# A change to a kernel

A Trainium2 kernel in Tile. Each change is traced through the code before it is run; then its result is given, and at the end why.

## The inputs

The reference program's inputs, by name, type and shape:

~~~text
x: float32 [64, 128, 128]
ctx_1024: float32 [64, 77, 128]
L0_xattn_norm1_w: float32 [128]
L0_xattn_norm1_b: float32 [128]
L0_xattn_norm2_w: float32 [128]
L0_xattn_norm2_b: float32 [128]
L0_xattn_norm3_w: float32 [128]
L0_xattn_norm3_b: float32 [128]
L0_xattn_gamma1: float32 [128]
L0_xattn_gamma2: float32 [128]
L0_xattn_fc1_w: float32 [4, 128]
L0_xattn_fc1_b: float32 [4]
L0_xattn_fc2_w: float32 [128, 4]
L0_xattn_fc2_b: float32 [128]
L1_xattn_gamma: float32 [128]
L1_xattn_beta: float32 [128]
L2_xattn_sa_ln_g: float32 [128]
L2_xattn_sa_ln_b: float32 [128]
L2_xattn_sa_in_w: float32 [384, 128]
L2_xattn_sa_in_b: float32 [384]
L2_xattn_sa_out_w: float32 [128, 128]
L2_xattn_sa_out_b: float32 [128]
L2_xattn_ca_q_ln_g: float32 [128]
L2_xattn_ca_q_ln_b: float32 [128]
L2_xattn_ca_kv_ln_g: float32 [128]
L2_xattn_ca_kv_ln_b: float32 [128]
L2_xattn_ca_in_w: float32 [384, 128]
L2_xattn_ca_in_b: float32 [384]
L2_xattn_ca_out_w: float32 [128, 128]
L2_xattn_ca_out_b: float32 [128]
L2_xattn_moe_ln_g: float32 [128]
L2_xattn_moe_ln_b: float32 [128]
L2_xattn_router_w: float32 [8, 128]
L2_xattn_router_b: float32 [8]
L2_xattn_e_fc1_w: float32 [8, 512, 128]
L2_xattn_e_fc1_b: float32 [8, 512]
L2_xattn_e_fc2_w: float32 [8, 128, 512]
L2_xattn_e_fc2_b: float32 [8, 128]
L3_xattn_Wq_s: float32 [16, 128, 8]
L3_xattn_bq_s: float32 [16, 8]
L3_xattn_Wk_s: float32 [16, 128, 8]
L3_xattn_bk_s: float32 [16, 8]
L3_xattn_Wv_s: float32 [16, 128, 8]
L3_xattn_bv_s: float32 [16, 8]
L3_xattn_Wo_s: float32 [128, 128]
L3_xattn_bo_s: float32 [128]
L3_xattn_Wq_c: float32 [16, 128, 8]
L3_xattn_bq_c: float32 [16, 8]
L3_xattn_Wk_c: float32 [16, 128, 8]
L3_xattn_bk_c: float32 [16, 8]
L3_xattn_Wv_c: float32 [16, 128, 8]
L3_xattn_bv_c: float32 [16, 8]
L3_xattn_Wo_c: float32 [128, 128]
L3_xattn_bo_c: float32 [128]
L3_xattn_W1: float32 [128, 512]
L3_xattn_b1: float32 [512]
L3_xattn_W2: float32 [512, 128]
L3_xattn_b2: float32 [128]
L3_xattn_g1: float32 [128]
L3_xattn_be1: float32 [128]
L3_xattn_g2: float32 [128]
L3_xattn_be2: float32 [128]
L3_xattn_g3: float32 [128]
L3_xattn_be3: float32 [128]
~~~

## The kernel

This version passes the check below.

~~~python
from contextlib import ExitStack
import concourse.bass as bass
import concourse.tile as tile
from concourse import mybir
from concourse._compat import with_exitstack
from concourse.masks import make_causal_mask, make_identity
F32 = mybir.dt.float32
BF16 = mybir.dt.bfloat16
AF = mybir.ActivationFunctionType
ALU = mybir.AluOpType
AX = mybir.AxisListType
PSUM = bass.MemoryType.PSUM
P = 128
NH = 16
DH = 8
NJ = 4
B = 64
SK = 77
NB = 4
NE = 8
NC = 4
SG = 2
NCOL = SG * NB
NT = (2 * P * NCOL + NE * (P - 1)) // P
NL = 3
EPS = 1e-5
MASKED = -1e30
MATS = [
    "2s_q", "2s_k", "2s_v", "2s_o", "2c_q", "2c_k", "2c_v", "2c_o",
    "3s_q", "3s_k", "3s_v", "3s_o", "3c_q", "3c_k", "3c_v", "3c_o",
]
COLS = [
    "n1_w", "n1_b", "n2_w", "n2_b", "sa_g", "sa_b", "caq_g", "caq_b", "cakv_g", "cakv_b",
    "moe_g", "moe_b", "2s_bq", "2s_bk", "2c_bq", "2c_bk", "3s_bq", "3s_bk", "3c_bq", "3c_bk", "fc1_b",
    "n3_w", "n3_b",
]
ROWS = [
    "n2_w", "n2_b", "n3_w", "n3_b", "gamma1", "gamma2", "fc2_b", "l1_g", "l1_b",
    "2s_bv", "2s_bo", "2c_bv", "2c_bo", "3s_bv", "3s_bo", "3c_bv", "3c_bo",
    "ff_b2", "g1", "be1", "g2", "be2", "g3", "be3",
]
def bc(ap, axis, n):
    ap = ap.unsqueeze(axis)
    shape = list(ap.shape)
    shape[axis] = n
    return ap.to_broadcast(shape)
def interleave(*gens):
    gens = [g for g in gens if g is not None]
    while gens:
        for g in list(gens):
            if next(g, "end") == "end":
                gens.remove(g)
@with_exitstack
def tile_xattn_chain(
    ctx: ExitStack,
    tc: tile.TileContext,
    x: bass.AP,
    context: bass.AP,
    mats: bass.AP,
    cols: bass.AP,
    rows: bass.AP,
    fc1: bass.AP,
    fc2: bass.AP,
    router: bass.AP,
    router_b: bass.AP,
    moe_w1: bass.AP,
    moe_b1: bass.AP,
    moe_w2: bass.AP,
    moe_b2: bass.AP,
    ff_w1: bass.AP,
    ff_b1: bass.AP,
    ff_w2: bass.AP,
    out: bass.AP,
):
    nc = tc.nc
    V, S, G, T = nc.vector, nc.scalar, nc.gpsimd, nc.tensor
    const = ctx.enter_context(tc.tile_pool(name="const", bufs=1))
    io = ctx.enter_context(tc.tile_pool(name="io", bufs=2))
    keep = ctx.enter_context(tc.tile_pool(name="keep", bufs=2))
    work = ctx.enter_context(tc.tile_pool(name="work", bufs=2))
    attn = ctx.enter_context(tc.tile_pool(name="attn", bufs=3))
    small = ctx.enter_context(tc.tile_pool(name="small", bufs=4))
    sets = ctx.enter_context(tc.tile_pool(name="sets", bufs=2))
    dram = ctx.enter_context(tc.tile_pool(name="dram", bufs=1, space=bass.MemoryType.DRAM))
    ps1 = ctx.enter_context(tc.tile_pool(name="ps1", bufs=3, space=PSUM))
    pso = ctx.enter_context(tc.tile_pool(name="pso", bufs=1, space=PSUM))
    ps4 = ctx.enter_context(tc.tile_pool(name="ps4", bufs=1, space=PSUM))
    def bank():
        return ps1.tile([P, 512], F32, tag="bank", name="bank")
    def banks():
        return ps4.tile([P, 4, 512], F32, tag="banks", name="banks")
    def load(t):
        X = io.tile([P, NB, P], F32, tag="X", name="X")
        nc.sync.dma_start(out=X, in_=x[t * NB : (t + 1) * NB].rearrange("b q d -> q b d"))
        C = io.tile([SK, NB, P + 1], F32, tag="C", name="C")
        nc.sync.dma_start(out=C[:, :, 0:P], in_=context[t * NB : (t + 1) * NB].rearrange("b q d -> q b d"))
        V.memset(C[:, :, P : P + 1], 1.0)
        return {"t": t, "X": X, "C": C}
    states = [load(0)]
    col_sb = const.tile([P, len(COLS)], F32, name="col_sb")
    nc.scalar.dma_start(out=col_sb, in_=cols)
    row_sb = const.tile([P, len(ROWS), P], F32, name="row_sb")
    nc.scalar.dma_start(out=row_sb, in_=rows.rearrange("r d -> (r d)").partition_broadcast(P))
    fc1_sb = const.tile([P, 4], F32, name="fc1_sb")
    nc.scalar.dma_start(out=fc1_sb, in_=fc1)
    fc2_sb = const.tile([4, P], F32, name="fc2_sb")
    nc.scalar.dma_start(out=fc2_sb, in_=fc2)
    mat_sb = const.tile([P, len(MATS), P], F32, name="mat_sb")
    nc.scalar.dma_start(out=mat_sb, in_=mats.rearrange("m p d -> p m d"))
    router_sb = const.tile([P, NE], F32, name="router_sb")
    nc.scalar.dma_start(out=router_sb, in_=router)
    router_b_sb = const.tile([P, NE], F32, name="router_b_sb")
    nc.scalar.dma_start(out=router_b_sb, in_=router_b.partition_broadcast(P))
    moe_b1_sb = const.tile([P, NE, NC], F32, name="moe_b1_sb")
    nc.scalar.dma_start(out=moe_b1_sb.rearrange("p e c -> p (e c)"), in_=moe_b1)
    moe_b2_sb = const.tile([NE, P], F32, name="moe_b2_sb")
    nc.scalar.dma_start(out=moe_b2_sb, in_=moe_b2)
    ff_b1_sb = const.tile([P, NC], F32, name="ff_b1_sb")
    nc.scalar.dma_start(out=ff_b1_sb, in_=ff_b1)
    ff_w1_sb = const.tile([P, 512], F32, name="ff_w1_sb")
    nc.scalar.dma_start(out=ff_w1_sb, in_=ff_w1)
    ff_w2_sb = const.tile([P, NC, P], F32, name="ff_w2_sb")
    nc.scalar.dma_start(out=ff_w2_sb, in_=ff_w2)
    col = {n: col_sb[:, i : i + 1] for i, n in enumerate(COLS)}
    row = {n: row_sb[:, i, :] for i, n in enumerate(ROWS)}
    mat = {n: mat_sb[:, i, :] for i, n in enumerate(MATS)}
    ident = const.tile([P, P], F32, name="ident")
    make_identity(nc, ident)
    ident16 = const.tile([P, P], BF16, name="ident16")
    V.tensor_copy(ident16, ident)
    byf = const.tile([P, 4], F32, name="byf")
    byf_ps = bank()
    for k, n_ in enumerate(("g1", "be1", "g2", "be2")):
        T.transpose(byf_ps[:, k * P : (k + 1) * P], row[n_], ident)
        V.tensor_copy(byf[:, k : k + 1], byf_ps[:, k * P : k * P + 1])
        col[n_] = byf[:, k : k + 1]
    for n_, m_ in (("be1", "3c_bo"), ("be2", "ff_b2")):
        V.tensor_tensor(row[n_], row[n_], row[m_], ALU.add)
    hmask = const.tile([P, NJ], F32, name="hmask")
    V.tensor_reduce(hmask, ident.rearrange("p (g j d) -> p j g d", j=NJ, d=DH), AX.XY, ALU.add)
    kbias = {}
    for n in ("2s", "2c", "3s", "3c"):
        kb = const.tile([P, NJ], F32, name=f"kb_{n}")
        V.tensor_scalar(kb, hmask, col[f"{n}_bk"], None, ALU.mult)
        kbias[n] = kb
    causal = const.tile([P, P], F32, name="causal")
    make_causal_mask(nc, causal, MASKED)
    causal16 = const.tile([P, NJ, P], BF16, name="causal16")
    V.tensor_copy(causal16, bc(causal, 1, NJ))
    jmask = const.tile([P, NJ], F32, name="jmask")
    V.tensor_reduce(jmask, ident.rearrange("p (r j) -> p j r", j=NJ), AX.X, ALU.add)
    mhalf = const.tile([P, NB], F32, name="mhalf")
    V.memset(mhalf, -0.5)
    below = const.tile([P, NE, NE], F32, name="below")
    V.memset(below, 0.0)
    for e in range(1, NE):
        V.memset(below[:, e, 0:e], 1.0)
    upto = const.tile([P, NE, NE], F32, name="upto")
    V.memset(upto, 0.0)
    for e in range(NE):
        V.memset(upto[:, e, 0 : e + 1], 1.0)
    ones = const.tile([P, P], F32, name="ones")
    V.memset(ones, 1.0)
    ones16 = const.tile([P, P], BF16, name="ones16")
    V.tensor_copy(ones16, ones)
    earlier = const.tile([P, P], BF16, name="earlier")
    V.tensor_scalar(earlier, causal, 0.0, None, ALU.is_lt)
    iota_i = const.tile([P, NT + 2], mybir.dt.int32, name="iota_i")
    G.iota(iota_i[:, 0:NT], [[1, NT]], base=0, channel_multiplier=0)
    G.iota(iota_i[:, NT : NT + 1], [[1, 1]], base=0, channel_multiplier=1)
    iota_f = const.tile([P, NT + 2], F32, name="iota_f")
    V.tensor_copy(iota_f[:, 0 : NT + 1], iota_i[:, 0 : NT + 1])
    tile_no, part_no, quarter_no = iota_f[:, 0:NT], iota_f[:, NT : NT + 1], iota_f[:, NT + 1 : NT + 2]
    for k in range(4):
        rows_k = slice(32 * k, 32 * k + 32)
        V.tensor_scalar(quarter_no[rows_k], part_no[rows_k], -32.0 * k, None, ALU.add)
    tile_rows = const.tile([P, NCOL], F32, name="tile_rows")
    V.tensor_scalar(tile_rows, tile_no[:, :NCOL], float(P), None, ALU.mult)
    b1s = const.tile([96, P], BF16, name="b1s")
    b1_ps = bank()
    T.transpose(b1_ps[:32, :P], moe_b1_sb.rearrange("p e c -> p (e c)"), ident)
    rest = work.tile([32, P], F32, tag="e2", name="rest", bufs=1)
    V.tensor_copy(b1s[0:32], b1_ps[:32, :P])
    V.tensor_tensor(rest, b1_ps[:32, :P], b1s[0:32], ALU.subtract)
    part16 = work.tile([32, P], BF16, tag="e1", name="part16", bufs=1)
    V.tensor_copy(part16, rest)
    V.tensor_copy(b1s[32:64], part16)
    V.tensor_tensor(rest, rest, part16, ALU.subtract)
    V.tensor_copy(b1s[64:96], rest)
    for c in range(1, NC):
        V.scalar_tensor_tensor(quarter_no, jmask[:, c : c + 1], -float(c), quarter_no, ALU.mult, ALU.add)
    V.tensor_scalar(quarter_no, quarter_no, 0.25, None, ALU.mult)
    sums = []
    for i in range(2):
        b = const.tile([P, NCOL // 2 + NCOL, NE], F32, name=f"sums{i}")
        V.memset(b[:, 0 : NCOL // 2, :], 0.0)
        sums.append(b)
    n_sets = x.shape[0] // NCOL
    sent, answered = [], []
    zero = work.tile([P, NL, P], F32, tag="ye", name="zero", bufs=2)
    V.memset(zero, 0.0)
    for i in range(n_sets):
        sent.append(dram.tile([NT * P, P], F32, name=f"sent{i}"))
        answered.append(dram.tile([NT * P, P], F32, name=f"answered{i}"))
        for k in range(0, NT, NL):
            nl = min(NL, NT - k)
            nc.sync.dma_start(
                out=sent[i][k * P : (k + nl) * P].rearrange("(a p) d -> p a d", p=P), in_=zero[:, :nl]
            )
    n = x.shape[0] // NB
    later_x = [dram.tile([P, NB * P], F32, name=f"later_x{t}") for t in range(n)]
    later_c = [dram.tile([P, NB * SK], F32, name=f"later_c{t}") for t in range(n)]
    vpads = []
    for i in range(2):
        vp = const.tile([P, NB, NH // 2, 64], F32, name=f"vpad{i}")
        V.memset(vp, 0.0)
        for at in (DH, 48 + DH):
            V.memset(vp[:, :, :, at : at + 1], 1.0)
        vpads.append(vp)
    recent = {}
    def normalize(src, p=P, pool=work, tag="xh", bufs=None):
        st = small.tile([P, NB, 6], F32, tag="st", name="st")
        mv = small.tile([P, NB, 2], F32, tag="mv", name="mv")
        for b in range(NB):
            V.bn_stats(st[:p, b, :], src[:, b, :])
        for b in range(NB):
            V.bn_aggr(mv[:p, b, :], st[:p, b, :])
        ve = small.tile([P, NB], F32, tag="ve", name="ve")
        V.tensor_scalar(ve[:p], mv[:p, :, 1], EPS, None, ALU.add)
        rs = small.tile([P, NB], F32, tag="rs", name="rs")
        G.tensor_tensor(rs[:p], ve[:p], mhalf[:p], ALU.pow)
        xh = pool.tile([P, NB, P], F32, tag=tag, name=tag, bufs=bufs)
        for b in range(NB):
            V.tensor_scalar(
                xh[:p, b, :], src[:, b, :], mv[:p, b, 0:1], rs[:p, b : b + 1], ALU.subtract, ALU.mult
            )
        return xh[:p]
    def affine(dst, xh, g, b, last=V):
        V.tensor_tensor(dst, xh, bc(row[g], 1, NB), ALU.mult)
        last.tensor_tensor(dst, dst, bc(row[b], 1, NB), ALU.add)
    def transposed(src, p=P):
        ps = bank()
        for b in range(NB):
            T.transpose(ps[:, b * p : (b + 1) * p], src[:, b, :], ident[:p, :p])
        return ps[:, : NB * p]
    def affine_t(xh, g, b, p=P, **where):
        pool, tag = where.get("pool", work), where.get("tag", "tT")
        dst = pool.tile([P, NB * p], F32, tag=tag, name=tag, bufs=where.get("bufs"))
        S.activation(dst, transposed(xh, p), AF.Identity, bias=col[b], scale=col[g])
        return dst
    def copy_t(src, p=P, **where):
        pool, tag = where.get("pool", work), where.get("tag", "tT")
        dst = pool.tile([P, NB * p], F32, tag=tag, name=tag, bufs=where.get("bufs"))
        S.copy(dst, transposed(src, p))
        return dst
    def softmax1(ps, nk, scale):
        m = small.tile([P, NB], F32, tag="m1", name="m1")
        V.tensor_reduce(m, ps, AX.X, ALU.max)
        pr = work.tile([P, NB, nk], F32, tag="pr", name="pr", bufs=1)
        V.tensor_tensor(pr, ps, bc(m, 2, nk), ALU.subtract)
        S.activation(pr, pr, AF.Exp, scale=scale)
        s = small.tile([P, NB], F32, tag="s1", name="s1")
        V.tensor_reduce(s, pr, AX.X, ALU.add)
        r = small.tile([P, NB], F32, tag="r1", name="r1")
        V.reciprocal(r, s)
        return pr, r
    def probs_t(pr, nk):
        ps = bank()
        for b in range(NB):
            T.transpose(ps[:nk, b * P : (b + 1) * P], pr[:, b, :], ident)
        pt = work.tile([P, NB, P], F32, tag="pt", name="pt", bufs=1)
        S.copy(pt[:nk].rearrange("k b q -> k (b q)"), ps[:nk])
        return pt[:nk]
    def mha(n, lane, qT, kT, nk, resid, dst, is_causal=False):
        ps = bank()
        T.matmul(ps, lhsT=mat[f"{n}_q"], rhs=qT, start=True, stop=True)
        QT = work.tile([P, NB, P], F32, tag="QT", name="QT")
        S.activation(QT.rearrange("p b q -> p (b q)"), ps, AF.Identity, bias=col[f"{n}_bq"])
        ps = bank()
        T.matmul(ps[:, : NB * nk], lhsT=mat[f"{n}_k"], rhs=kT, start=True, stop=True)
        KX = work.tile([P, NJ, NB, P], F32, tag="KX", name="KX")
        src = ps[:, : NB * nk].rearrange("p (b k) -> p b k", b=NB)
        for j in range(2):
            V.tensor_scalar(
                KX[:, j, :, :nk], src, hmask[:, j : j + 1], kbias[n][:, j : j + 1], ALU.mult, ALU.add
            )
        for j in range(2, NJ):
            S.activation(
                KX[:, j, :, :nk], src, AF.Identity, bias=kbias[n][:, j : j + 1], scale=hmask[:, j : j + 1]
            )
        ps = bank()
        for b in range(NB):
            T.matmul(
                ps[:nk, b * P : (b + 1) * P], lhsT=kT[:, b * nk : (b + 1) * nk], rhs=mat[f"{n}_v"],
                start=True, stop=True,
            )
        vp = vpads[lane]
        for k, at in enumerate((0, 48)):
            V.tensor_tensor(
                vp[:nk, :, :, at : at + DH],
                ps[:nk].rearrange("k (b h i d) -> k b h i d", b=NB, i=2, d=DH)[:, :, :, k],
                bc(row[f"{n}_bv"][:nk], 1, NB).rearrange("k b (h i d) -> k b h i d", i=2, d=DH)[:, :, :, k],
                ALU.add,
            )
        if resid is not None:
            G.tensor_tensor(dst, resid, bc(row[f"{n}_bo"], 1, NB), ALU.add)
        yield
        O = work.tile([P, NB, P], F32, tag="O", name="O")
        def softmax(b):
            sc = banks()
            if is_causal:
                for g in range(4):
                    T.matmul(
                        sc[:, g, :], lhsT=ident16, rhs=causal16.rearrange("p j k -> p (j k)"),
                        start=True, stop=False,
                    )
            for g in range(4):
                part = slice(32 * g, 32 * g + 32)
                T.matmul(
                    sc[:, g, : NJ * nk].rearrange("q (j k) -> q j k", j=NJ),
                    lhsT=QT[part, b, :], rhs=KX[part, :, b, :nk],
                    start=not is_causal, stop=True,
                )
            halves = []
            for half in range(2):
                scores = sc[:, 2 * half : 2 * half + 2, : NJ * nk].rearrange("q i (j k) -> q i j k", j=NJ)
                m = small.tile([P, 2, NJ], F32, tag="m", name="m")
                recent["max"] = V.tensor_reduce(m, scores, AX.X, ALU.max)
                pr = attn.tile([P, 2, NJ, nk], F32, tag="pr", name="pr", bufs=4)
                V.tensor_tensor(pr, scores, bc(m, 3, nk), ALU.subtract)
                S.activation(pr, pr, AF.Exp, scale=DH**-0.5)
                halves.append(pr)
            return halves
        def turned(pr):
            pT = attn.tile([P, 2, NJ, P], F32, tag="pT", name="pT")
            for i in range(2):
                pt = bank()
                for j in range(NJ):
                    T.transpose(pt[:nk, j * P : (j + 1) * P], pr[:, i, j, :], ident)
                S.copy(pT[:nk, i].rearrange("k j q -> k (j q)"), pt[:nk])
            return pT
        def weighted(b, half, pT, po):
            for k in range(2):
                for g in range(4):
                    T.matmul(
                        po[32 * g : 32 * g + 32, half * P : half * P + P],
                        lhsT=vp[:nk, b, 4 * half + g, 32 * k : 32 * k + 32], rhs=pT[:nk, g // 2, g % 2 * 2 + k, :],
                        start=k == 0, stop=k == 1,
                    )
        def divided(b, po):
            oT = work.tile([P, 2, P], F32, tag="oT", name="oT")
            S.copy(oT.rearrange("p r q -> p (r q)"), po)
            on = bank()
            for r in range(2):
                T.transpose(on[:, r * P : (r + 1) * P], oT[:, r, :], ident)
            heads = on[:, 0 : 2 * P].rearrange("q (h c) -> q h c", c=16)
            rs = small.tile([P, NH], F32, tag="rs16", name="rs16")
            V.reciprocal(rs, heads[:, :, DH])
            V.tensor_tensor(
                O[:, b, :].rearrange("q (h d) -> q h d", d=DH), heads[:, :, 0:DH], bc(rs, 2, DH), ALU.mult
            )
        probs, turns = {}, {}
        for i in range(NB + 2):
            if i < NB:
                probs[i] = softmax(i)
            if i >= 2:
                po = pso.tile([P, 2 * P], F32, tag="po", name="po")
            if 0 <= i - 1 < NB:
                halves = probs.pop(i - 1)
                turns[i - 1, 0] = turned(halves[0])
            if i >= 2:
                weighted(i - 2, 0, turns.pop((i - 2, 0)), po)
            if 0 <= i - 1 < NB:
                turns[i - 1, 1] = turned(halves[1])
            if i >= 2:
                weighted(i - 2, 1, turns.pop((i - 2, 1)), po)
                divided(i - 2, po)
            yield
        OT = copy_t(O)
        ps = bank()
        for b in range(NB):
            T.matmul(
                ps[:, b * P : (b + 1) * P], lhsT=OT[:, b * P : (b + 1) * P], rhs=mat[f"{n}_o"],
                start=True, stop=True,
            )
        V.tensor_tensor(dst, dst, ps.rearrange("q (b d) -> q b d", b=NB), ALU.add)
        yield
    def stream(name="xr"):
        return keep.tile([P, NB, P], F32, tag="xr", name=name, bufs=6)
    def front(st):
        X, C = st["X"], st["C"]
        Cx = C[:, :, 0:P]
        ch = normalize(Cx, SK)
        cps = transposed(ch, SK)
        nXT = work.tile([P, NB * SK], F32, tag="nXT", name="nXT", bufs=1)
        S.activation(nXT, cps, AF.Identity, bias=col["n1_b"], scale=col["n1_w"])
        kvT = work.tile([P, NB * SK], F32, tag="kvT", name="kvT", bufs=2)
        S.activation(kvT, cps, AF.Identity, bias=col["cakv_b"], scale=col["cakv_g"])
        CT = copy_t(Cx, SK, tag="CT", bufs=1)
        nc.sync.dma_start(out=later_c[st["t"]], in_=CT)
        ps = bank()
        for b in range(NB):
            T.matmul(ps[:SK, 4 * b : 4 * b + 4], lhsT=nXT[:, b * SK : (b + 1) * SK], rhs=fc1_sb, start=True, stop=True)
        v4 = small.tile([SK, NB, 4], F32, tag="v4", name="v4")
        V.tensor_copy(v4.rearrange("k b f -> k (b f)"), ps[:SK, : 4 * NB])
        yield
        kp = work.tile([SK, NB, P], F32, tag="e1", name="kp", bufs=1)
        V.tensor_scalar(kp, Cx, 0.0, None, ALU.min)
        S.activation(kp, kp, AF.Exp)
        kr = work.tile([SK, NB, P], F32, tag="e2", name="kr", bufs=1)
        S.activation(kr, Cx, AF.Relu)
        V.scalar_tensor_tensor(kp, kp, -1.0, kr, ALU.add, ALU.add)
        KV = work.tile([P, NB, P + 1], F32, tag="KV", name="KV", bufs=1)
        ps = banks()
        for b in range(NB):
            at = (b % 2) * (P + 1)
            T.matmul(ps[:, b // 2, at : at + P + 1], lhsT=kp[:, b, :], rhs=C[:, b, :], start=True, stop=True)
        S.copy(KV.rearrange("d (i b) e -> d i (b e)", i=2), ps[:, 0:2, : 2 * (P + 1)])
        yield
        xh = normalize(X)
        nF = work.tile([P, NB, P], F32, tag="nF", name="nF", bufs=1)
        affine(nF, xh, "n2_w", "n2_b", G)
        nFT = affine_t(xh, "n2_w", "n2_b")
        ps = bank()
        for b in range(NB):
            T.matmul(
                ps[:, b * SK : (b + 1) * SK], lhsT=nFT[:, b * P : (b + 1) * P], rhs=nXT[:, b * SK : (b + 1) * SK],
                start=True, stop=True,
            )
        pr, r = softmax1(ps[:, : NB * SK].rearrange("q (b k) -> q b k", b=NB), SK, P**-0.5)
        V.tensor_tensor(pr, pr, bc(r, 2, SK), ALU.mult)
        yield
        pt = probs_t(pr, SK)
        ps = bank()
        for b in range(NB):
            T.matmul(ps[:4, b * P : (b + 1) * P], lhsT=v4[:, b, :], rhs=pt[:, b, :], start=True, stop=True)
        h4 = work.tile([4, NB * P], F32, tag="e2", name="h4", bufs=1)
        S.activation(h4, ps[:4], AF.Gelu, bias=col["fc1_b"][:4])
        ps = bank()
        for b in range(NB):
            T.matmul(ps[:, b * P : (b + 1) * P], lhsT=h4[:, b * P : (b + 1) * P], rhs=fc2_sb, start=True, stop=True)
        ca = work.tile([P, NB, P], F32, tag="ca", name="ca", bufs=1)
        V.tensor_tensor(ca, ps.rearrange("q (b d) -> q b d", b=NB), bc(row["fc2_b"], 1, NB), ALU.add)
        yield
        xh = normalize(ca)
        nxT = affine_t(xh, "n3_w", "n3_b")
        nx = work.tile([P, NB, P], F32, tag="nx", name="nx", bufs=1)
        affine(nx, xh, "n3_w", "n3_b")
        ps = bank()
        for b in range(NB):
            one = nxT[:, b * P : (b + 1) * P]
            T.matmul(ps[:, b * P : (b + 1) * P], lhsT=one, rhs=one, start=True, stop=True)
        pr, r = softmax1(ps.rearrange("q (b k) -> q b k", b=NB), P, P**-0.5)
        yield
        pt = probs_t(pr, P)
        ps = bank()
        for b in range(NB):
            T.matmul(ps[:, b * P : (b + 1) * P], lhsT=pt[:, b, :], rhs=nx[:, b, :], start=True, stop=True)
        x0 = stream("x0")
        for b in range(NB):
            V.scalar_tensor_tensor(
                x0[:, b, :], ps[:, b * P : (b + 1) * P], r[:, b : b + 1], row["gamma1"], ALU.mult, ALU.mult
            )
        V.tensor_tensor(x0, x0, ca, ALU.add)
        V.tensor_tensor(x0, x0, bc(row["gamma2"], 1, NB), ALU.mult)
        V.tensor_tensor(x0, x0, nF, ALU.add)
        yield
        ps = transposed(x0)
        qp = work.tile([P, NB * P], F32, tag="e1", name="qp", bufs=1)
        V.tensor_scalar(qp, ps, 0.0, None, ALU.min)
        qr = work.tile([P, NB * P], F32, tag="e2", name="qr", bufs=1)
        S.activation(qr, ps, AF.Relu)
        S.activation(qp, qp, AF.Exp)
        V.scalar_tensor_tensor(qp, qp, -1.0, qr, ALU.add, ALU.add)
        ps = banks()
        for b in range(NB):
            at = (b % 2) * (P + 1)
            T.matmul(
                ps[:, b // 2, at : at + P + 1], lhsT=qp[:, b * P : (b + 1) * P], rhs=KV[:, b, :],
                start=True, stop=True,
            )
        both = ps[:, 0:2, : 2 * (P + 1)].rearrange("q i (b e) -> q i b e", b=2)
        z = small.tile([P, 2, 2], F32, tag="z", name="z")
        V.tensor_scalar(z, both[:, :, :, P], 1e-6, None, ALU.add)
        V.reciprocal(z, z)
        xa = work.tile([P, NB, P], F32, tag="e2", name="xa", bufs=1)
        for b in range(NB):
            V.scalar_tensor_tensor(
                xa[:, b, :], both[:, b // 2, b % 2, 0:P], z[:, b // 2, b % 2 : b % 2 + 1], x0[:, b, :],
                ALU.mult, ALU.add,
            )
        x1 = stream("x1")
        affine(x1, normalize(xa), "l1_g", "l1_b")
        st["kvT"], st["x1"] = kvT, x1
        yield
    def middle(st, lane):
        kvT, x1 = st["kvT"], st["x1"]
        qT = affine_t(normalize(x1), "sa_g", "sa_b")
        x2 = stream("x2")
        yield from mha("2s", lane, qT, qT, P, x1, x2)
        qT = affine_t(normalize(x2), "caq_g", "caq_b")
        x3 = stream("x3")
        yield from mha("2c", lane, qT, kvT, SK, x2, x3)
        xh = normalize(x3, pool=keep, tag="xm", bufs=SG + 1)
        hT = affine_t(xh, "moe_g", "moe_b")
        ps = bank()
        for b in range(NB):
            T.matmul(ps[:, b * NE : (b + 1) * NE], lhsT=hT[:, b * P : (b + 1) * P], rhs=router_sb, start=True, stop=True)
        lg = small.tile([P, NB, NE], F32, tag="lg", name="lg")
        V.tensor_tensor(
            lg, ps[:, : NB * NE].rearrange("q (b e) -> q b e", b=NB), bc(router_b_sb, 1, NB), ALU.add
        )
        others, own = bc(lg, 2, NE), bc(lg, 3, NE)
        ge = small.tile([P, NB, NE, NE], F32, tag="ge", name="ge", bufs=1)
        V.tensor_tensor(ge, others, own, ALU.is_ge)
        V.tensor_tensor(ge, ge, bc(below, 1, NB), ALU.mult)
        gt = small.tile([P, NB, NE, NE], F32, tag="gt", name="gt", bufs=1)
        V.tensor_tensor(gt, others, own, ALU.is_gt)
        V.tensor_tensor(ge, ge, gt, ALU.max)
        at = st["t"] % SG * NB
        rank, gate = st["set"]["rank"][:, at : at + NB, :], st["set"]["gate"][:, at : at + NB, :]
        V.tensor_reduce(rank, ge, AX.X, ALU.add)
        top = small.tile([P, NB], F32, tag="top", name="top")
        V.tensor_reduce(top, lg, AX.X, ALU.max)
        V.tensor_tensor(gate, lg, bc(top, 2, NE), ALU.subtract)
        S.activation(gate, gate, AF.Exp)
        V.scalar_tensor_tensor(
            gate.rearrange("q b e -> q (b e)"), rank.rearrange("q b e -> q (b e)"), 2.0,
            gate.rearrange("q b e -> q (b e)"), ALU.is_lt, ALU.mult,
        )
        V.tensor_reduce(top, gate, AX.X, ALU.add)
        V.reciprocal(top, top)
        V.tensor_tensor(gate, gate, bc(top, 2, NE), ALU.mult)
        yield
        ps = bank()
        for b in range(NB):
            T.transpose(ps[:NE, b * P : (b + 1) * P], gate[:, b, :], ident)
        gT = work.tile([NE, NB * P], F32, tag="y", name="gT", bufs=2)
        V.tensor_copy(gT, ps[:NE])
        ps = bank()
        for b in range(NB):
            T.matmul(ps[:, b * P : (b + 1) * P], lhsT=gT[:, b * P : (b + 1) * P], rhs=moe_b2_sb, start=True, stop=True)
        x3b = work.tile([P, NB, P], F32, tag="y", name="x3b", bufs=2)
        V.tensor_tensor(x3b, x3, ps.rearrange("q (b d) -> q b d", b=NB), ALU.add)
        yield
        nc.sync.dma_start(out=later_x[st["t"]], in_=x3b.rearrange("q b d -> q (b d)"))
        st["xh"] = xh
    def hidden(hT, w1, b1, func):
        h1 = []
        for c in range(NC):
            h1.append(work.tile([P, NB * P], F32, tag="h1", name="h1", bufs=4))
            ps = bank()
            T.matmul(ps, lhsT=w1[:, c * P : (c + 1) * P], rhs=hT, start=True, stop=True)
            S.activation(h1[c], ps, func, bias=b1[:, c : c + 1])
        return h1
    def back(h1, w2):
        ps = bank()
        for b in range(NB):
            for c in range(NC):
                T.matmul(
                    ps[:, b * P : (b + 1) * P], lhsT=h1[c][:, b * P : (b + 1) * P], rhs=w2[:, c, :],
                    start=c == 0, stop=c == NC - 1,
                )
        return ps.rearrange("q (b d) -> q b d", b=NB)
    def new_set():
        return {
            n: sets.tile([P, NCOL, NE], F32, tag=n, name=n) for n in ("rank", "gate")
        }
    def dispatch(i):
        se = states[i * SG]["set"]
        rank, gate = se["rank"], se["gate"]
        first = sets.tile([P, NCOL, NE], F32, tag="first", name="first", bufs=1)
        V.tensor_scalar(first, rank, 1.0, None, ALU.is_lt)
        took = sets.tile([P, NCOL, NE], F32, tag="took", name="took", bufs=1)
        V.tensor_scalar(took, rank, 2.0, None, ALU.is_lt)
        took16 = sets.tile([P, NCOL, NE], BF16, tag="took16", name="took16", bufs=1)
        V.tensor_copy(took16, took)
        lead, step = NCOL // 2, 1
        V.tensor_copy(sums[0][:, lead:, :], took)
        src = 0
        while step < NCOL:
            V.tensor_tensor(
                sums[1 - src][:, lead:, :], sums[src][:, lead:, :], sums[src][:, lead - step : lead - step + NCOL, :], ALU.add
            )
            src, step = 1 - src, 2 * step
        upto16 = sets.tile([P, NCOL + 1, NE], BF16, tag="upto16", name="upto16", bufs=1)
        V.tensor_copy(upto16, sums[src][:, lead - 1 :, :])
        yield
        ps = bank()
        before, count = ps[:, 0 : NCOL * NE], ps[:, NCOL * NE : NCOL * NE + NE]
        T.matmul(before, lhsT=earlier, rhs=took16.rearrange("p c e -> p (c e)"), start=True, stop=False)
        T.matmul(before, lhsT=ones16, rhs=upto16[:, 0:NCOL, :].rearrange("p c e -> p (c e)"), start=False, stop=True)
        T.matmul(count, lhsT=ones16, rhs=upto16[:, NCOL, :], start=True, stop=True)
        full = sets.tile([P, NE, NCOL], F32, tag="full", name="full", bufs=1)
        V.tensor_tensor(full, bc(count, 2, NCOL), bc(tile_rows, 1, NE), ALU.is_gt)
        tiles = small.tile([P, NE], F32, tag="tiles", name="tiles")
        V.tensor_reduce(tiles, full, AX.X, ALU.add)
        ends = small.tile([P, NE, NE], F32, tag="ends", name="ends", bufs=1)
        V.tensor_tensor(ends, bc(tiles, 1, NE), upto, ALU.mult)
        end = small.tile([P, NE], F32, tag="end", name="end")
        V.tensor_reduce(end, ends, AX.X, ALU.add)
        begin = small.tile([P, NE], F32, tag="begin", name="begin")
        V.tensor_tensor(begin, end, tiles, ALU.subtract)
        V.tensor_scalar(begin, begin, float(P), None, ALU.mult)
        row_no = sets.tile([P, NCOL, NE], F32, tag="row_no", name="row_no", bufs=1)
        V.tensor_tensor(
            row_no, before.rearrange("p (c e) -> p c e", e=NE), bc(begin, 1, NCOL), ALU.add
        )
        V.tensor_tensor(took, took, first, ALU.subtract)
        where = sets.tile([P, 2, NCOL], F32, tag="where", name="where", bufs=1)
        gates = sets.tile([P, 2, NCOL], F32, tag="gates", name="gates", bufs=3)
        for k, mask in enumerate((first, took)):
            V.tensor_tensor(full.rearrange("p e c -> p (e c)"), mask.rearrange("p c e -> p (c e)"), row_no.rearrange("p c e -> p (c e)"), ALU.mult)
            V.tensor_reduce(where[:, k, :], full.rearrange("p e c -> p (e c)").rearrange("p (c e) -> p c e", e=NE), AX.X, ALU.add)
            V.tensor_tensor(mask, mask, gate, ALU.mult)
            V.tensor_reduce(gates[:, k, :], mask, AX.X, ALU.add)
        rows_i = sets.tile([P, 2, NCOL], mybir.dt.int32, tag="rows_i", name="rows_i", bufs=3)
        V.tensor_copy(rows_i, where)
        yield
        past = sets.tile([P, NT, NE], BF16, tag="past", name="past", bufs=1)
        V.tensor_tensor(past, bc(tile_no, 2, NE), bc(end, 1, NT), ALU.is_ge)
        expert = sets.tile([P, NT], F32, tag="expert", name="expert", bufs=1)
        V.tensor_reduce(expert, past, AX.X, ALU.add)
        V.tensor_scalar(expert, expert, float(NE - 1), None, ALU.min)
        picks = sets.tile([96, NT, NC], BF16, tag="picks", name="picks")
        V.scalar_tensor_tensor(
            picks, bc(expert[:96], 2, NC), quarter_no[:96], bc(jmask[:96], 1, NT), ALU.is_equal, ALU.mult
        )
        weights_i = sets.tile([P, NT], mybir.dt.int32, tag="weights_i", name="weights_i")
        V.tensor_copy(weights_i, expert)
        writes, per = [], 2 if i < n_sets - 1 else 4
        for c in range(NCOL):
            for k in range(2):
                w = G.indirect_dma_start(
                    out=sent[i], out_offset=bass.IndirectOffsetOnAxis(ap=rows_i[:, k, c : c + 1], axis=0),
                    in_=states[i * SG + c // NB]["xh"][:, c % NB, :], in_offset=None,
                )
                for other in writes:
                    tc.declare_no_dep(w.ins, other.ins, reason="different rows")
                if len(writes) % per == 0 and writes:
                    tc.add_manual_dep(
                        w.ins, recent["max"].ins.name,
                        mybir.DependencyInfo(mybir.DependencyClass.Sync, mybir.DependencyReason.DATA), reason="pace",
                    )
                writes.append(w)
                if len(writes) % per == 0:
                    yield
        se.update(gates=gates, rows_i=rows_i, picks=picks, weights_i=weights_i, writes=writes)
    def experts(i):
        se = states[i * SG]["set"]
        for k in range(0, NT, NL):
            nl = min(NL, NT - k)
            rows_k = slice(k * P, (k + nl) * P)
            xe = work.tile([P, NL, P], F32, tag="xe", name="xe", bufs=2)
            r = nc.sync.dma_start(out=xe[:, :nl], in_=sent[i][rows_k].rearrange("(a p) d -> p a d", p=P))
            if k == 0:
                for w in se["writes"]:
                    tc.add_manual_dep(r.ins, w.ins.name, mybir.DependencyInfo(mybir.DependencyClass.Sync, mybir.DependencyReason.DATA), reason="rows")
            ps = bank()
            for a in range(nl):
                T.transpose(ps[:, a * P : (a + 1) * P], xe[:, a, :], ident)
            xT = work.tile([P, NL * P], F32, tag="xT", name="xT", bufs=2)
            S.activation(xT[:, : nl * P], ps[:, : nl * P], AF.Identity, bias=col["moe_b"], scale=col["moe_g"])
            eo = bank()
            for a in range(nl):
                we = work.tile([P, 2, NC, P], F32, tag="we", name="we", bufs=3)
                e = nc.sync.value_load(se["weights_i"][0:1, k + a : k + a + 1], min_val=0, max_val=NE - 1)
                nc.sync.dma_start(
                    out=we[:, 0].rearrange("p c d -> p (c d)"), in_=moe_w1[:, bass.DynSlice(e, 1), :].rearrange("p e f -> p (e f)")
                )
                nc.sync.dma_start(
                    out=we[:, 1].rearrange("p c d -> p (c d)"),
                    in_=moe_w2[:, bass.DynSlice(e, 1)].rearrange("p e c d -> p (e c d)"),
                )
                ps = bank()
                T.matmul(
                    ps.rearrange("p (c q) -> p c q", c=NC), lhsT=b1s, rhs=bc(se["picks"][:, k + a, :], 2, P),
                    start=True, stop=False,
                )
                for c in range(NC):
                    T.matmul(
                        ps[:, c * P : (c + 1) * P], lhsT=we[:, 0, c, :], rhs=xT[:, a * P : (a + 1) * P],
                        start=False, stop=c == NC - 1,
                    )
                he = work.tile([P, NC, P], F32, tag="h1", name="he", bufs=4)
                S.activation(he.rearrange("p c q -> p (c q)"), ps, AF.Gelu)
                for c in range(NC):
                    T.matmul(
                        eo[:, a * P : (a + 1) * P], lhsT=he[:, c, :], rhs=we[:, 1, c, :], start=c == 0, stop=c == NC - 1
                    )
                if a < nl - 1:
                    yield
            ye = work.tile([P, NL, P], F32, tag="ye", name="ye", bufs=2)
            V.tensor_copy(ye[:, :nl].rearrange("p a d -> p (a d)"), eo[:, : nl * P])
            nc.sync.dma_start(out=answered[i][rows_k].rearrange("(a p) d -> p a d", p=P), in_=ye[:, :nl])
            yield
    def second_half(st, lane):
        t = st["t"]
        i = t // SG
        x4 = stream("x4")
        nc.sync.dma_start(out=x4.rearrange("q b d -> q (b d)"), in_=later_x[t])
        CT = work.tile([P, NB * SK], F32, tag="CTr", name="CTr", bufs=2)
        nc.sync.dma_start(out=CT, in_=later_c[t])
        se = st["set"]
        for b in range(NB):
            c = t % SG * NB + b
            for k in range(2):
                ans = work.tile([P, P], F32, tag="ans", name="ans", bufs=3)
                G.indirect_dma_start(
                    out=ans, out_offset=None, in_=answered[i],
                    in_offset=bass.IndirectOffsetOnAxis(ap=se["rows_i"][:, k, c : c + 1], axis=0),
                )
                V.scalar_tensor_tensor(
                    x4[:, b, :], ans, se["gates"][:, k, c : c + 1], x4[:, b, :], ALU.mult, ALU.add
                )
        yield
        xT = copy_t(x4)
        xs = stream("xs")
        yield from mha("3s", lane, xT, xT, P, x4, xs, is_causal=True)
        xh = normalize(xs)
        xT = affine_t(xh, "g1", "be1")
        xs = stream("xs")
        affine(xs, xh, "g1", "be1")
        yield from mha("3c", lane, xT, CT, SK, None, xs)
        xh = normalize(xs)
        xT = affine_t(xh, "g2", "be2")
        xs = stream("xs")
        affine(xs, xh, "g2", "be2")
        h1 = hidden(xT, ff_w1_sb, ff_b1_sb, AF.Relu)
        V.tensor_tensor(xs, xs, back(h1, ff_w2_sb), ALU.add)
        y = work.tile([P, NB, P], F32, tag="y", name="y", bufs=2)
        affine(y, normalize(xs), "g3", "be3", G)
        nc.sync.dma_start(out=out[t * NB : (t + 1) * NB].rearrange("b q d -> q b d"), in_=y)
        yield
    def begun(t):
        while len(states) < min(n, t + 2):
            states.append(load(len(states)))
        states[t]["set"] = states[t - t % SG]["set"] if t % SG else new_set()
        return front(states[t])
    def beside(a, b):
        gens = [a, b]
        while gens:
            for g in list(gens):
                if next(g, "end") == "end":
                    gens.remove(g)
            yield
    done, sent_sets, answered_sets = [], [], []
    def firsts():
        yield from begun(0)
        for t in range(n):
            yield from beside(middle(states[t], 0), begun(t + 1) if t + 1 < n else iter(()))
            done.append(t)
    def sends():
        for i in range(n_sets):
            while (i + 1) * SG - 1 not in done:
                yield
            yield from dispatch(i)
            sent_sets.append(i)
    def seconds():
        for i in range(n_sets):
            while i not in sent_sets:
                yield
            yield from experts(i)
            answered_sets.append(i)
    first, send, second, thirds, t = firsts(), sends(), seconds(), {}, 0
    step = 0
    while t < n or thirds:
        ahead = next(first, "end") != "end"
        next(send, None)
        if step % 2 == 0 or not ahead:
            next(second, None)
        for lane in (1, 0):
            if lane not in thirds and t < n and t // SG in answered_sets and (lane or not ahead):
                thirds[lane] = second_half(states[t], lane)
                t += 1
            if lane in thirds and next(thirds[lane], "end") == "end":
                del thirds[lane]
        step += 1
_OUTS = [((B, P, P), "float32")]
def _laid_out(i):
    import numpy as np
    i = {k: np.asarray(v) for k, v in i.items()}
    L0, L1, L2, L3 = "L0_xattn_", "L1_xattn_", "L2_xattn_", "L3_xattn_"
    mats, cols, rows = {}, {}, {}
    for n, w in (("2s", "sa"), ("2c", "ca")):
        for k, part in enumerate("qkv"):
            mats[f"{n}_{part}"] = i[f"{L2}{w}_in_w"][k * P : (k + 1) * P].T
            (rows if part == "v" else cols)[f"{n}_b{part}"] = i[f"{L2}{w}_in_b"][k * P : (k + 1) * P]
        mats[f"{n}_o"] = i[f"{L2}{w}_out_w"].T
        rows[f"{n}_bo"] = i[f"{L2}{w}_out_b"]
    for n, w in (("3s", "s"), ("3c", "c")):
        for part in "qkv":
            mats[f"{n}_{part}"] = i[f"{L3}W{part}_{w}"].transpose(1, 0, 2).reshape(P, P)
            (rows if part == "v" else cols)[f"{n}_b{part}"] = i[f"{L3}b{part}_{w}"].reshape(P)
        mats[f"{n}_o"] = i[f"{L3}Wo_{w}"]
        rows[f"{n}_bo"] = i[f"{L3}bo_{w}"]
    for n in ("1", "2", "3"):
        for d in (cols, rows):
            d[f"n{n}_w"], d[f"n{n}_b"] = i[f"{L0}norm{n}_w"], i[f"{L0}norm{n}_b"]
        rows[f"g{n}"], rows[f"be{n}"] = i[f"{L3}g{n}"], i[f"{L3}be{n}"]
    for n, w in (("sa", "sa_ln"), ("caq", "ca_q_ln"), ("cakv", "ca_kv_ln"), ("moe", "moe_ln")):
        cols[f"{n}_g"], cols[f"{n}_b"] = i[f"{L2}{w}_g"], i[f"{L2}{w}_b"]
    cols["fc1_b"] = np.pad(i[f"{L0}fc1_b"], (0, P - 4))
    rows["gamma1"], rows["gamma2"], rows["fc2_b"] = i[f"{L0}gamma1"], i[f"{L0}gamma2"], i[f"{L0}fc2_b"]
    rows["l1_g"], rows["l1_b"], rows["ff_b2"] = i[f"{L1}gamma"], i[f"{L1}beta"], i[f"{L3}b2"]
    return {
        "x": i["x"],
        "context": i["ctx_1024"],
        "mats": np.stack([mats[n] for n in MATS]),
        "cols": np.stack([cols[n] for n in COLS], axis=1),
        "rows": np.stack([rows[n] for n in ROWS]),
        "fc1": i[f"{L0}fc1_w"].T,
        "fc2": i[f"{L0}fc2_w"].T,
        "router": i[f"{L2}router_w"].T,
        "router_b": i[f"{L2}router_b"],
        "moe_w1": i[f"{L2}e_fc1_w"].transpose(2, 0, 1),
        "moe_b1": i[f"{L2}e_fc1_b"].reshape(NE * NC, P).T,
        "moe_w2": i[f"{L2}e_fc2_w"].reshape(NE, P, NC, P).transpose(3, 0, 2, 1),
        "moe_b2": i[f"{L2}e_fc2_b"],
        "ff_w1": i[f"{L3}W1"],
        "ff_b1": i[f"{L3}b1"].reshape(NC, P).T,
        "ff_w2": i[f"{L3}W2"].reshape(NC, P, P).transpose(1, 0, 2),
    }
def kernel(**inputs):
    import numpy as _np
    import concourse.bacc as _bacc
    import concourse.tile as _tile
    from concourse import mybir as _mybir
    from concourse.bass_utils import run_bass_kernel_spmd as _run
    nc = _bacc.Bacc("TRN2", target_bir_lowering=False, num_devices=1)
    arrays, args = {}, []
    for name, a in _laid_out(inputs).items():
        a = _np.ascontiguousarray(a)
        arrays[f"in_{name}_dram"] = a
        args.append(nc.dram_tensor(f"in_{name}_dram", a.shape, _mybir.dt.from_np(a.dtype), kind="ExternalInput").ap())
    for i, (shape, dtype) in enumerate(_OUTS):
        dt = _mybir.dt.from_np(_np.dtype(dtype))
        args.append(nc.dram_tensor(f"out_{i}_dram", shape, dt, kind="ExternalOutput").ap())
    with _tile.TileContext(nc) as tc:
        tile_xattn_chain(tc, *args)
    r = _run(nc, [arrays], core_ids=[0])
    got = tuple(r.results[0][f"out_{i}_dram"] for i in range(len(_OUTS)))
    return got[0]
~~~

## The check

Each version is built for the chip and then run in the instruction-level simulator with its race detector on. The run must end, and the outputs must be finite and agree with the reference within bounds. A version can fail by a data race, a semaphore race, a deadlock, NaN or inf, wrong values, a read of memory that it has not written, or a refusal by the build. The simulator fills memory that was never written with NaN and refuses most reads of bytes that still belong to an earlier tile. Tile gives a tile its slot at its first write; tiles of one tag take their slots in the order in which the code first writes them, while other ready work may be reordered; a deadlock over slots is found when the kernel is built. The race detector takes semaphore waits and drains, with what follows from them, as order. Queue order serves between TensorE's matmuls and transposes, except in the row-tile case below; on another engine it does not order a compute instruction's write after an earlier compute instruction's read, whatever the distance. It also counts as data races, when nothing orders them, two engines on one PSUM bank and 32-partition quadrant, reads included; two matmuls from different row tiles of one tiling mode into one bank and quadrant; and two Pool instructions in which different Q7 cores both read or both write the same 16 partitions, the cores being counted from each operand's start partition. A wait on an engine's compute instruction covers its earlier compute instructions. Most reads of SBUF or PSUM bytes last written under another tensor's name are refused, padding included.

## Change 1, to the kernel above

~~~diff
--- before.py
+++ after.py
@@ -745,9 +745,15 @@
                     gens.remove(g)
             yield
     done, sent_sets, answered_sets = [], [], []
+    def begun_late(t, steps):
+        for _ in range(steps):
+            yield
+        yield from begun(t)
     def firsts():
-        yield from begun(0)
-        for t in range(n):
+        yield from beside(begun(0), begun(1))
+        yield from beside(beside(middle(states[0], 0), middle(states[1], 1)), begun_late(2, 12))
+        done.extend(range(SG))
+        for t in range(2, n):
             yield from beside(middle(states[t], 0), begun(t + 1) if t + 1 < n else iter(()))
             done.append(t)
     def sends():
~~~

### Trace

1. Inventory, in diff order.
   - `begun_late(t, steps)` is a new generator. It yields `steps` times and then runs `begun(t)`.
   - `yield from beside(begun(0), begun(1))` traces fronts 0 and 1 alternately. It touches, among others, tags `X`, `C`, `nXT`, `kvT`, `CT`, `e1`, `e2`, `KV`, `nF`, `pr`, `pt`, `ca`, `nx`, `xr`, and PSUM tags `bank` (3 slots) and `banks` (1 slot).
   - The next line traces middles 0 and 1 on lanes 0 and 1, with front 2 after 12 steps. It touches `vpads[0]`, `vpads[1]`, attention tags and `xm`.
   - `done.extend(range(SG))` marks 0 and 1 done, and the loop then starts at t=2.

2. Argument evaluation. `begun` contains no yield, so `begun(0)` and `begun(1)` run when called. `begun(0)` loads state 1 and calls `new_set()`. `begun(1)` loads state 2 and takes `states[0]["set"]`, since 1 % 2 is 1. Every name therefore exists. `X` and `C` have two slots, so load 2 waits for front 0 to finish with X(0) and C(0). Front 0 reads C(0) up to its second segment and X(0) in its third. That wait alone is harmless if front 0 can advance.

3. Can front 0 advance? By hand, the first round of `beside` traces segment 1 of front 0, then segment 1 of front 1. Bank requests in order:
   - b0 `cps` of front 0, b1 from `copy_t`, b2 the fc1 matmul of front 0.
   - b3 `cps` of front 1, b4 from `copy_t`, b5 the fc1 matmul of front 1.
   
   Segment 2 asks only for `banks`, once per front. Segment 3 of front 0 asks for b6 (`affine_t`) and b7, the score matmul `rhs=nXT[:, b * SK : (b + 1) * SK]`.

4. `nXT` has `bufs=1`. nXT(0) is written in segment 1 and last read by the matmul into b7. nXT(1) is first written in front 1's segment 1 by `S.activation(nXT, cps, ...)`, so that write needs the release of nXT(0), hence b7's matmul. Could the scheduler bring b7's matmul forward? Its first write is bound by tag order: b7 comes after b5. The first write of b5 is `T.matmul(ps[:SK, 4 * b : 4 * b + 4], lhsT=nXT[...], rhs=fc1_sb, ...)` of front 1, which reads nXT(1). The chain is nXT(1) write → release of nXT(0) → b7 write → b5 write → nXT(1) write. It closes on itself, whatever the three bank slots hold.

5. Is the loop dependent on that one tag? Check `KV`, also `bufs=1`. KV(0) is written in segment 2 and read in segment 7 by `rhs=KV[:, b, :]`, which writes a `banks` tile. The order of `banks` tiles is front 0 segment 2, front 1 segment 2, front 0 segment 7. The second is released only after `S.copy(KV..., ps[:, 0:2, ...])` into KV(1). That copy needs KV(0) released, hence the segment 7 matmul. The matmul needs the single `banks` slot, still held by the second tile. This is a second, independent cycle.

6. Does the earlier schedule have the same shape? There, `begun(0)` ran alone and later only one front ran beside one `middle`. `middle` uses neither `nXT` nor `KV`, so nXT(t) was fully read before nXT(t+1) was requested. The overlap of two fronts is new.

7. Remaining places. Lanes 0 and 1 in the two middles select different `vpads`. Could a second half share a lane? `thirds` starts only when set 0 is answered, and `dispatch(0)` waits for `done` to contain 1, which is appended after both middles. Lane 0 stays barred while `ahead`. Lane 1 is free by then. `rank` and `gate` slices use `at = st["t"] % SG * NB`, giving columns 0–3 and 4–7, which are disjoint. When front 2 begins after 12 yields, `begun(2)` makes the tiles of set 1, for which `sets` has a second slot, and `states[2]` is already loaded. `recent["max"]` is filled by the middles before `dispatch` reads it. None of these adds an earlier failure.

8. Weighing. Both cycles follow from one-slot tags and first-write order per tag, and neither depends on timing. Other ready work may move, but the needed matmuls are themselves first writes of tiles held behind the blocked ones. The forecast is that slot allocation finds no way forward while the kernel is being built, before any data could be compared: a deadlock, met first at `nXT` of front 1.

Verdict before the run: it deadlocks (chance of passing: 4 in 100).

### Result

The version deadlocked.

~~~text
DeadlockException: Deadlock detected!
Tile nXT_412 (needed by I-413, InstActivation from kernel.py::396) is waiting for a slot of tag 'nXT' (without tag= or offset=, a tile's tag is its name) of pool 'work' (bufs=1); all of that tag's slots are held by nXT_369.
Tile nF_520 (needed by I-521, InstTensorTensor from kernel.py::239) is waiting for a slot of tag 'nF' (without tag= or offset=, a tile's tag is its name) of pool 'work' (bufs=1); all of that tag's slots are held by nF_476.
Tile KV_450 (needed by I-456, InstTensorCopy from kernel.py::418) is waiting for a slot of tag 'KV' (without tag= or offset=, a tile's tag is its name) of pool 'work' (bufs=1); all of that tag's slots are held by KV_437.
Tile C_2466 (needed by I-2468, InstMemset from kernel.py::97) is waiting for a slot of tag 'C' (without tag= or offset=, a tile's tag is its name) of pool 'io' (bufs=2); all of that tag's slots are held by C_1925, C_342.
Tile X_2464 (needed by I-2465, InstDMACopy from kernel.py::94) is waiting for a slot of tag 'X' (without tag= or offset=, a tile's tag is its name) of pool 'io' (bufs=2); all of that tag's slots are held by X_1923, X_340.
If the tiles on a line above must be live at the same time, raise bufs= for their tag or give some of them another tag.
  line 845, in kernel: with _tile.TileContext(nc) as tc:
~~~

## Trying a fix

Steps 4 and 5 found this fault: nXT_412 waiting on nXT_369, and KV_450 on KV_437, are front 1 waiting on front 0, and nF_520 on nF_476 is alike. The repair must finish tracing front 0 before front 1 starts; extra slots would need several large tags raised.

~~~diff
--- before.py
+++ after.py
@@ -751,5 +751,6 @@
         yield from begun(t)
     def firsts():
-        yield from beside(begun(0), begun(1))
+        yield from begun(0)
+        yield from begun(1)
         yield from beside(beside(middle(states[0], 0), middle(states[1], 1)), begun_late(2, 12))
         done.extend(range(SG))
~~~

Each front now ends before the next one writes nXT, nF or KV. The paired middles remain and are the risk: they share three pT slots, four pr slots and one po. The waiting work can still drain, because weighted matmuls free pT and divided frees po. kvT fits: both slots are read by the ninth step, before front 2 starts. The six xr and three xm slots also suffice, so a pass is likely. Chance of passing: 90 in 100.

The patched version passed the check.

The run confirms that finishing front 0 before front 1 ends the deadlock, and that the paired middles fit their slots. It does not test raising slot counts, and the patched version was not run on a chip. The patch cures the fault. It gives up the overlap of fronts 0 and 1. The word "must" in the proposal was too strict: for `nXT`, `nF` and `KV` it is enough that front 0's last read of each tile is traced before front 1 asks for its own, so these tags alone would let the first segment of front 1 run beside the last of front 0. Front 1 could instead run beside `middle(states[0], 0)`, as in the kernel before the change.

## Why change 1 failed

The deciding rule is stated under "The check": Tile gives a slot at a tile's first write, and tiles of one tag are first written in the order of the code. Before the change only one front was in progress at a time, beside a `middle` that writes none of the one-slot tags `nXT`, `nF` and `KV`, so each tile's last reader was traced before the next tile was requested.

On a chip. The build stops while the instructions are being ordered, so no program exists and nothing reaches a chip.

The trace in hindsight. The forecast was right, by the real cause. Step 4 decided it, and its count of `bank` tiles from step 3 recounts correctly as b0 to b7. Step 5's wait on `KV` is in the message too, and the patched version lacks it because KV(0) is read before KV(1) is requested. The trace did not follow `nF`, which the message also lists. nF(0) is read last in segment 6, by `V.tensor_tensor(x0, x0, nF, ALU.add)`, while nF(1) is requested in segment 3 of front 1. The failing build could not test all of step 7. The patched version keeps the paired middles and the delay of 12, and its pass agrees with step 7 on lanes, sets and `recent["max"]`.

To carry over. When a change interleaves two instances of a generator that share a tag with too few slots for both, find the last reader of each tile whose slot the other instance waits for. Then check whether that reader, or anything it depends on, needs a tile that stands, within its tag, behind a tile whose first write or needed release depends on the waiting instance.
